# Graph message passing, mixture-of-experts layers and selection of nodes by score

A Trainium2 kernel in Tile, and a series of changes to it. Each change is traced through the code, then its result is given.

The last part, `part4`, walks 49 blocks of 128 nodes, gathers edge rows by indirect DMA, and aggregates them into PSUM tiles named `pa4` through one-hot matrices. Python generators interleave the emission: `tick` resumes each generator at a tick number, `post2` handles one block, and `group` handles the two to four blocks that `GS` assigns to it. A group runs normalisations on VectorE and ScalarE, splits its result into two fp16 halves in `zh4`, transposes them on TensorE, and runs a two-layer FFN through the PSUM pools `pf` and `py`. The list `self.locks` decides which generator may emit next, for instance `chain` for two groups and `ffn` for one. Tile gives each tile its slot at its first write and adds the semaphores, so the emission order has to leave every reused slot free.

## The inputs

The reference program's inputs, by name, type and shape:

~~~text
x: float32 [6250, 256]
src: int32 [100000]
dst: int32 [100000]
edge_weight: float32 [100000]
L0_gnn_W0: float32 [256, 256]
L0_gnn_b0: float32 [256]
L0_gnn_g0: float32 [256]
L0_gnn_beta0: float32 [256]
L0_gnn_W1: float32 [256, 256]
L0_gnn_b1: float32 [256]
L0_gnn_g1: float32 [256]
L0_gnn_beta1: float32 [256]
L0_ffn_Wr: float32 [256, 8]
L0_ffn_br: float32 [8]
L0_ffn_ln_g: float32 [8, 256]
L0_ffn_ln_b: float32 [8, 256]
L0_ffn_W1: float32 [8, 256, 1024]
L0_ffn_b1: float32 [8, 1024]
L0_ffn_W2: float32 [8, 1024, 256]
L0_ffn_b2: float32 [8, 256]
L1_gnn_W_self: float32 [256, 256]
L1_gnn_b_self: float32 [256]
L1_gnn_W_msg: float32 [256, 256]
L1_gnn_b_msg: float32 [256]
L1_gnn_ln_gamma: float32 [256]
L1_gnn_ln_beta: float32 [256]
L1_ffn_attention_mask: float32 [8, 1, 1, 512]
L1_ffn_wr: float32 [256, 1]
L1_ffn_br: float32 [1]
L1_ffn_w1: float32 [256, 1024]
L1_ffn_b1: float32 [1024]
L1_ffn_w2: float32 [1024, 256]
L1_ffn_b2: float32 [256]
~~~

## The kernel

This version passes the check below. Parts that the changes do not touch are left out, as marked.

~~~python
from contextlib import ExitStack
import concourse.bass as bass
import concourse.tile as tile
from concourse import mybir
F32 = mybir.dt.float32
F16 = mybir.dt.float16
I32 = mybir.dt.int32
AF = mybir.ActivationFunctionType
OP = mybir.AluOpType
AX = mybir.AxisListType
PSUM = bass.MemoryType.PSUM
SYNC = mybir.DependencyInfo(mybir.DependencyClass.Sync, mybir.DependencyReason.DATA)
N = 6250
D = 256
E = 100000
P = 128
NB = 49
NPAD = NB * P
SB = 256
NI = 25
R = 18
NR = (E + R - 1) // R
JG = 7
NJG = NB // JG
IC = NI * R
SX = 16.0
SW = 64.0
EPS = 1e-5
FAR = 16384
NE = 8
HID = 1024
TB = 256
REG = NPAD + TB
NBLK = 56
ROW = 2 * D + 8
NPERM = NE * REG + TB
WC1 = 2 * 2 * HID + 24
WCOL = WC1 + 8 * 2 * D + D
C2 = (E + P - 1) // P
KK = N // 2 - 1
LEAD = 7
HOTJ = 5
REST = 42
ATB = 5
PARTS = [0], [1, 2], [3, 4, 5, 6]
PRE = -60
OT = 8
RING = 56
RAW = 16
TAIL = 1, 5
PH = 2
HOLD = 0
FAST = 4
FIN = 3
HOTS = 2
SU = 8.0
WMAX = 30.0
def bc(ap, shape):
    return ap.to_broadcast(shape)
def bc_rows(ap, n):
    return bass.AP(tensor=ap.tensor, offset=ap.offset, ap=[[0, n], [1, ap.shape[1]]])
class K:
    def __init__(self, ctx, tc, A):
        self.ctx, self.tc, self.nc, self.A = ctx, tc, tc.nc, A
        self.ed, self.lin, self.rows = {}, {}, {}
    def pool(self, name, bufs=1, psum=False):
        if psum:
            return self.tc.tile_pool(name=name, bufs=bufs, space=PSUM)
        return self.tc.tile_pool(name=name, bufs=bufs)
    def consts(self):
        nc = self.nc
        cp = self.cp
        def iota(name, shape, pattern, base, cm, dt):
            f = cp.tile(shape, F32, name=name + "f")
            nc.gpsimd.iota(f, pattern=pattern, base=base, channel_multiplier=cm,
                           allow_small_or_imprecise_dtypes=True)
            if dt == F32:
                return f
            h = cp.tile(shape, F16, name=name)
            nc.vector.tensor_copy(h, f)
            return h
# ... lines 82 to 85 left out
        self.identf = cp.tile([P, P], F32, name="identf")
        nc.vector.tensor_scalar(self.identf, jp, 0.0, None, op0=OP.is_equal)
        self.ident = cp.tile([P, P], F16, name="ident")
        nc.vector.tensor_scalar(self.ident, jp, 0.0, None, op0=OP.is_equal)
        self.stri = cp.tile([P, P], F16, name="stri")
        nc.vector.tensor_scalar(self.stri, jp, 0.0, None, op0=OP.is_gt)
        self.itri = cp.tile([P, P], F16, name="itri")
        nc.vector.tensor_scalar(self.itri, jp, 0.0, None, op0=OP.is_ge)
        self.ltf = cp.tile([P, P], F32, name="ltf")
        nc.vector.tensor_scalar(self.ltf, jp, 0.0, None, op0=OP.is_lt)
        self.ones = cp.tile([P, P], F16, name="ones")
        nc.vector.memset(self.ones, 1.0)
        self.mhalf = cp.tile([P, 16], F32, name="mhalf")
        nc.vector.memset(self.mhalf, -0.5)
    def rsqrt(self, out, var, n, eps, scale=1.0):
        nc = self.nc
        t = self.wk.tile([P, n], F32, name=f"rs{n}")
        s2 = 1.0 / (scale * scale)
        nc.vector.tensor_scalar(t, var, s2, eps * s2, op0=OP.mult, op1=OP.add)
        nc.gpsimd.tensor_tensor(out, t, self.mhalf[:, :n], op=OP.pow)
    def norm0(self, g, pool, low):
        nc = self.nc
        rows = slice(g * JG * P, (g + 1) * JG * P)
        xb = pool.tile([P, JG, D], F32, name="xb", bufs=2)
        nc.sync.dma_start(xb, self.A["x"][rows, :].rearrange("(c p) f -> p c f", p=P))
        yield 20
        st = pool.tile([P, JG, 6], F32, name="st0")
        mv = pool.tile([P, JG, 2], F32, name="mv0")
# ... lines 114 to 119 left out
        t = pool.tile([P, JG], F32, name="t0")
        s2 = 1.0 / (SX * SX)
        nc.vector.tensor_scalar(t, mv[:, :, 1], s2, EPS * s2, op0=OP.mult, op1=OP.add)
        rs = pool.tile([P, JG], F32, name="rs0")
# ... lines 124 to 126 left out
        nm = pool.tile([P, JG], F32, name="nm0")
        nc.vector.scalar_tensor_tensor(nm, mv[:, :, 0], -1.0, rs, op0=OP.mult, op1=OP.mult)
        yield 2
        xf = pool.tile([P, JG, D], F32, name="xf", bufs=1)
# ... lines 131 to 138 left out
    def windows(self, pool):
        nc, A = self.nc, self.A
        NH = A["heads"].shape[1]
        hi = pool.tile([P, NH], I32, name="hi")
        nc.sync.dma_start(hi, A["heads"])
        yield
        hb = pool.tile([P, NH], I32, name="hb")
        nc.vector.tensor_scalar(hb, hi, 7, None, op0=OP.arith_shift_right)
        for gs in PARTS:
            js = slice(gs[0] * JG, (gs[-1] + 1) * JG)
            n = js.stop - js.start
            cm = pool.tile([P, n, NH], F16, name=f"cm{n}")
            nc.vector.tensor_tensor(cm, bc(hb[:, None, :], [P, n, NH]), bc(self.jblk[:, js, None], [P, n, NH]), op=OP.is_lt)
            ch = pool.tile([P, n], F16, name=f"ch{n}")
# ... lines 153 to 157 left out
            r0 = pool.tile([P, n], F32, name=f"r0{n}")
            nc.vector.tensor_scalar(r0, pc, -1.0, 0.0, op0=OP.add, op1=OP.max)
            idx = pool.tile([P, n], I32, name=f"idx{n}")
# ... lines 161 to 168 left out
    def bucket_consts(self, big, pool, tmp):
        nc = self.nc
        m = tmp.tile([P, NI], F32, name="im64")
        nc.gpsimd.iota(m, pattern=[[1, NI]], base=-64, channel_multiplier=0, allow_small_or_imprecise_dtypes=True)
        f = tmp.tile([P, SB], F32, name="i256")
        nc.gpsimd.iota(f, pattern=[[1, SB]], base=0, channel_multiplier=0, allow_small_or_imprecise_dtypes=True)
        self.first = pool.tile([P, NI, R], F16, name="first")
# ... lines 176 to 178 left out
        self.iotaI, self.iotaL, self.iotaS, self.iotaD = (
            q.tile([P, n, r], F16, name=s) for q, n, r, s in
# ... lines 181 to 183 left out
    def edges(self, g, pool, late):
# ... lines 185 to 187 left out
        ti = pool.tile([P, JG, R], I32, name="ti")
        tj = pool.tile([P, JG, R], I32, name="tj")
# ... lines 190 to 192 left out
        sl = pool.tile([P, JG, R], F16, name="sl", bufs=2)
        nc.vector.scalar_tensor_tensor(sl, ti, -256.0, src, op0=OP.mult, op1=OP.add)
        dl = pool.tile([P, JG, R], F16, name="dl", bufs=2)
# ... lines 196 to 198 left out
        v = pool.tile([P, JG, R], F32, name="v")
        nc.vector.tensor_tensor(v, tj, bc(self.jblk[:, js, None], [P, JG, R]), op=OP.is_equal)
        yield 2
        sb = pool.tile([P, JG, R], F16, name="sb", bufs=2)
# ... lines 203 to 205 left out
    def bucket(self, g, t, pool, po, pr, late):
# ... lines 207 to 209 left out
        B = pool.tile(full, F16, name="B", bufs=3)
        BS = pool.tile([P, 2 * NI, R], F16, name="BS", bufs=3)
# ... lines 212 to 216 left out
        run = pool.tile([P, NI, R], F16, name="run", bufs=2)
# ... lines 218 to 224 left out
        if late:
            c = pool.tile([P, NI, R], F16, name="cr", bufs=2)
            nc.scalar.copy(c, p)
            yield 3
            u = pool.tile([P, NI, R], F16, name="u", bufs=2)
            nc.gpsimd.tensor_tensor(u, c, B, op=OP.mult)
            yield 5
        else:
            u = pool.tile([P, NI, R], F16, name="u", bufs=2)
            nc.vector.tensor_tensor(u, p, B, op=OP.mult)
        rk = pool.tile([P, R], F16, name="rk", bufs=2)
# ... lines 236 to 238 left out
        oh = pool.tile([P, P, R], F16, name="oh", bufs=2)
# ... lines 240 to 253 left out
    def flag1(self, pool, ps):
        nc = self.nc
        t = pool.tile([P, NI, NB], F16, name="fgt")
        c = pool.tile([P, 1], F32, name="fgc")
        nc.vector.tensor_scalar(t, self.slD, 0.0, None, op0=OP.is_gt)
        nc.vector.tensor_reduce(c, t, op=OP.add, axis=AX.XY)
        ch = pool.tile([P, 1], F16, name="fgh")
        nc.vector.tensor_copy(ch, c)
        pf = ps()
        nc.tensor.matmul(pf, self.ones, ch, start=True, stop=True)
        nc.vector.tensor_scalar(self.fl1, pf, float(E), None, op0=OP.is_equal)
    def split(self, out_hi, out_lo, src, scale, tmp):
        nc = self.nc
        nc.vector.tensor_scalar(out_hi, src, scale, None, op0=OP.mult)
        nc.vector.scalar_tensor_tensor(out_lo, src, scale, out_hi, op0=OP.mult, op1=OP.subtract)
    def lin_weights(self, pool, tmp, name, scale):
        nc = self.nc
        w = self.A[name]
        n = w.shape[1]
        f = tmp.tile([P, 2, n], F32, name="lw" + str(n))
        nc.sync.dma_start(f, w.rearrange("(k p) n -> p k n", p=P))
        yield 12
        h = self.lin[name] = pool.tile([P, 2, 2, n], F16, name="h_" + name)
        self.split(h[:, :, 0, :], h[:, :, 1, :], f, scale, tmp)
    def row2(self, pool, tmp, names, scale):
        nc = self.nc
        n = self.A[names[0]].shape[1]
        f = tmp.tile([2, n], F32, name="rf")
        nc.sync.dma_start(f, bc_rows(self.A[names[0]], 2))
        if len(names) > 1:
            g = tmp.tile([2, n], F32, name="rg")
# ... lines 285 to 288 left out
        hi = tmp.tile([2, n], F16, name="rhi")
        lo = tmp.tile([2, n], F16, name="rlo")
        self.split(hi, lo, f, scale, tmp)
        yield 3
        r = self.rows[names[0]] = pool.tile([P, n], F16, name="r_" + names[0])
        nc.vector.memset(r, 0.0)
        d = tmp.tile([2, n], F16, name="rd")
# ... lines 296 to 298 left out
    def vec(self, pool, name):
        t = pool.tile([P, self.A[name].shape[1]], F32, name="v_" + name)
        self.nc.sync.dma_start(t, bc_rows(self.A[name], P))
        return t
    def setup(self, big, tw):
        nc, A = self.nc, self.A
        self.Rb0 = big.tile([P, 8], F32, name="Rb0")
        nc.vector.tensor_scalar(self.Rb0, self.jblk[:, 0:8], float(REG), None, op0=OP.mult)
        self.Rb = big.tile([P, 8], F32, name="Rb")
        nc.vector.tensor_copy(self.Rb, self.Rb0)
        z = tw.tile([P, ROW], F32, name="zrow")
# ... lines 310 to 315 left out
        self.Wr = big.tile([P, 2, 8], F32, name="Wr")
# ... lines 317 to 324 left out
        t = tw.tile([P, NE, 12], F32, name="ebgs")
# ... lines 326 to 334 left out
    def mp_psum(self, ctx):
        self.pt = ctx.enter_context(self.pool("pt", 2, True))
        self.pu = ctx.enter_context(self.pool("pu", 2, True))
        self.px = ctx.enter_context(self.pool("px", 1, True))
    def bank(self, n, shape, dt=F32):
        t = self.pt.tile([P, 2, SB], F32, name="pa") if n == 2 else self.px.tile([P, 2, SB], F32, name=f"q{n}")
# ... lines 341 to 352 left out
    def p4_pools(self, ctx):
        self.pa = ctx.enter_context(self.pool("pa", 2, True))
        self.p4 = ctx.enter_context(self.pool("p4", 1, True))
        self.px = ctx.enter_context(self.pool("px4", 1, True))
        self.pf = ctx.enter_context(self.pool("pf", 2, True))
        self.py = ctx.enter_context(self.pool("py", 1, True))
        self.w4 = ctx.enter_context(self.pool("w4", 1))
    def hots(self, i, g):
        nc = self.nc
        js = slice(g * JG, (g + 1) * JG)
        w = min(SB, NPAD - i * SB)
        d = self.wa.tile([P, P, JG], F16, name="dm")
        nc.vector.tensor_tensor(d, bc(self.slD[:, i, None, js], [P, P, JG]), self.iotaD, op=OP.is_equal)
        s = self.wa.tile([P, SB, JG], F16, name="sm")
        nc.vector.tensor_tensor(s[:, 0:w], bc(self.slS[:, i, None, js], [P, w, JG]), self.iotaS[:, 0:w], op=OP.is_equal)
        return d, s
    def build(self, i, g, d, s):
# ... lines 370 to 372 left out
        at = self.wa.tile([P, JG, SB], F16, name="at", bufs=ATB)
        for t in range(JG):
            if t % 2 == 0:
                p = self.pt.tile([P, 2, SB], F32, name="pa")
# ... lines 377 to 382 left out
    def apply(self, i, j, first, last, at, xhl, extra, acc):
        nc = self.nc
        for h in range(min(2, NB - 2 * i)):
            w = at[:, j % JG, h * P:(h + 1) * P]
            nc.tensor.matmul(acc[h][:, 0:D], w, xhl[:, j, 0:D], start=first, stop=last and not extra,
                             skip_group_check=True)
            nc.tensor.matmul(acc[h][:, 0:D + extra], w, xhl[:, j, D:2 * D + extra], start=False, stop=last,
                             skip_group_check=True)
    def halves(self, u):
        nc, wp = self.nc, self.wp
        uh = wp.tile([P, 2, D], F16, name="uh")
        nc.scalar.copy(uh[:, 0, :], u)
        nc.gpsimd.tensor_sub(uh[:, 1, :], u, uh[:, 0, :])
        return uh
    def tr(self, uh):
        nc = self.nc
        pT = self.bank(0, (2, 2, P), F16)
        for a in range(2):
            for k in range(2):
                nc.tensor.transpose(pT[:, a, k, :], uh[:, a, k * P:(k + 1) * P], self.ident)
        return pT
    def tr_out(self, pT):
        uT = self.wp.tile([P, 2, 2, P], F16, name="uT")
        self.nc.scalar.copy(uT, pT)
        return uT
    def linear(self, uT, W, brow):
        nc = self.nc
        ph = self.bank(1, (D,))
        nc.tensor.matmul(ph, self.ones, brow, start=True, stop=False)
        for k in range(2):
            for a, b in ((0, 0), (0, 1), (1, 0)):
                nc.tensor.matmul(ph, uT[:, a, k, :], W[:, k, b, :], start=False, stop=(k == 1 and a == 1))
        return ph
    def stats(self, ph, eps, s=""):
        nc, wp = self.nc, self.wp
        st = wp.tile([P, 6], F32, name="st" + s)
        mv = wp.tile([P, 2], F32, name="mv" + s)
        nc.vector.bn_stats(st, ph)
        nc.vector.bn_aggr(mv, st)
        t = wp.tile([P, 1], F32, name="ve" + s)
        nc.vector.tensor_scalar(t, mv[:, 1:2], eps, None, op0=OP.add)
        return t, mv
    def spread(self, todo, n, gen, slots):
        for k in slots:
            todo.setdefault(n + k, []).append(gen)
    def run_todo(self, todo, n=None):
        for m in (sorted(todo) if n is None else [n]):
            for f in todo.pop(m, []):
                next(f, None)
    SLOTS_A = (-12, 9, 11, 13, 15, 17, 26, 28, 30, 32, 35)
    SLOTS_B = (-12, 2, 4, 12, 14, 18, 22, 25, 30, 33, 38, 41, 44, 47, 52, 56, 60, 64, 69, 73, 80, 84, 92, 93)
    def graph(self, big, ewx):
# ... lines 435 to 439 left out
        self.Ew = ew.tile([P, NB, 2 * R], I32, name="Ew")
# ... lines 441 to 450 left out
        pr0 = lambda: self.bank(2, (NI, R))
        def steps(gen, k=999):
            for _ in range(k):
                if next(gen, None) is None:
                    break
# ... lines 456 to 487 left out
        def builds():
            todo = [(i, j // JG) for p, i, j in tiles if j % JG == 0]
            hot = [self.hots(*todo.pop(0))]
            for p, i, j in tiles:
                if j % JG == 0:
                    b = self.build(i, j // JG, *hot.pop())
                if j % JG == HOTJ and todo:
                    hot.append(self.hots(*todo.pop(0)))
                ats[i, j // JG] = next(b)
                yield
# ... lines 498 to 500 left out
        for n, (p, i, j) in enumerate(tiles):
# ... lines 502 to 505 left out
            if j == parts[p][0]:
                acc = [self.pu.tile([P, D + 2], F32, name=f"acc{h}") for h in range(2)]
# ... lines 508 to 518 left out
        def load(k):
            if k < NI * NJG:
                i, g = divmod(k, NJG)
                w = min(SB, NPAD - i * SB)
                at = self.wa.tile([P, JG, SB], F16, name="at", bufs=ATB)
                nc.sync.dma_start(at[:, :, 0:w], self.AT[i, :, g * JG:(g + 1) * JG, 0:w])
                ats[i, g] = at
# ... lines 526 to 528 left out
        for k in range(NI * NB):
            n = n0 + k
            i, j = divmod(k, NB)
            if j == 0:
                acc = [self.pu.tile([P, D + 2], F32, name=f"acc{h}") for h in range(2)]
# ... lines 534 to 546 left out
    def partial(self, blk, acc, p):
        t = self.wa.tile([P, D + 1], F32, name="par", bufs=4)
        self.nc.scalar.copy(t, acc[:, 0:D + 1])
        yield 2
        self.nc.sync.dma_start(self.PART[p, blk * P:(blk + 1) * P, :], t)
    def post_a(self, blk, acc, part=False):
        nc, wp = self.nc, self.wp
        xin = wp.tile([P, D], F32, name="xin")
        nc.sync.dma_start(xin, self.X0F[blk * P:(blk + 1) * P, :])
        if part:
            pa = [wp.tile([P, D + 1], F32, name="xr", bufs=2 * len(PARTS) - 2) for _ in PARTS[1:]]
# ... lines 558 to 564 left out
        dg = wp.tile([P, 1], F32, name="dg")
# ... lines 566 to 568 left out
        u = wp.tile([P, D], F32, name="u")
# ... lines 570 to 581 left out
        rs = wp.tile([P, 1], F32, name="rs")
        nc.gpsimd.tensor_tensor(rs, t, self.mhalf[:, :1], op=OP.pow)
        yield
        hn = wp.tile([P, D], F32, name="hn")
# ... lines 586 to 590 left out
        hh = wp.tile([P, D], F32, name="h")
        nc.scalar.activation(hh, hn, AF.Silu)
        nc.scalar.activation(self.x1hl[:, blk, 0:D], hh, AF.Copy, scale=SX)
        hs = wp.tile([P, D], F32, name="hs")
# ... lines 595 to 597 left out
    def post_b(self, blk, acc):
        nc, wp = self.nc, self.wp
        rows = slice(blk * P, (blk + 1) * P)
        h1 = wp.tile([P, D], F32, name="xin")
        nc.sync.dma_start(h1, self.H1F[rows, :])
        xr = wp.tile([P, D + 1], F32, name="xr", bufs=2 * len(PARTS) - 2)[:, 0:D]
        nc.sync.dma_start(xr, self.A["x"][rows, :])
        yield
        u = wp.tile([P, D], F32, name="u")
# ... lines 607 to 618 left out
        rs = wp.tile([P, 1], F32, name="rs")
        nc.gpsimd.tensor_tensor(rs, t, self.mhalf[:, :1], op=OP.pow)
        yield
        hn = wp.tile([P, D], F32, name="hn")
# ... lines 623 to 627 left out
        hh = wp.tile([P, D], F32, name="h")
        nc.scalar.activation(hh, hn, AF.Silu)
        yield
        x1 = wp.tile([P, D], F32, name="x1")
# ... lines 632 to 636 left out
        rs = wp.tile([P, 1], F32, name="rsb")
        nc.gpsimd.tensor_tensor(rs, t, self.mhalf[:, :1], op=OP.pow)
        yield
        nm = wp.tile([P, 1], F32, name="nm")
        nc.vector.scalar_tensor_tensor(nm, mv[:, 0:1], -1.0, rs, op0=OP.mult, op1=OP.mult)
        xt = wp.tile([P, D], F32, name="xt")
# ... lines 643 to 645 left out
        rs = wp.tile([P, 1], F32, name="rsc")
# ... lines 647 to 652 left out
        xT = wp.tile([P, 2, P], F32, name="xT")
        nc.scalar.copy(xT, pX)
        rs2 = wp.tile([P, 1], F32, name="rs2")
        nc.vector.tensor_scalar(rs2, rs, SX, None, op0=OP.mult)
        nm = wp.tile([P, 1], F32, name="nmc")
        nc.vector.scalar_tensor_tensor(nm, mv[:, 0:1], -1.0, rs2, op0=OP.mult, op1=OP.mult)
        xn = wp.tile([P, D], F32, name="xn")
# ... lines 660 to 665 left out
        rf = wp.tile([P, ROW // 2], F32, name="row", bufs=3)
# ... lines 667 to 669 left out
        lg = wp.tile([P, 8], F32, name="lg")
        nc.vector.tensor_tensor(lg, pr[:, 0:8], self.br, op=OP.add)
        m8 = wp.tile([P, 8], F32, name="m8")
        nc.vector.max(m8, lg)
        i8 = wp.tile([P, 8], mybir.dt.uint32, name="i8")
        nc.vector.max_index(i8, m8, lg)
        e2 = wp.tile([P, 2], F32, name="e2")
        nc.vector.tensor_copy(e2, i8[:, 0:2])
        oh = wp.tile([P, 2, 8], F32, name="oh")
        nc.vector.tensor_tensor(oh, bc(e2[:, :, None], [P, 2, 8]), bc(self.jblk[:, None, 0:8], [P, 2, 8]), op=OP.is_equal)
        M = wp.tile([P, 8], F16, name="M")
        nc.vector.tensor_tensor(M, oh[:, 0], oh[:, 1], op=OP.add)
        dl = wp.tile([P, 1], F32, name="dl")
# ... lines 683 to 686 left out
        th = wp.tile([P, 1], F32, name="th")
        nc.scalar.activation(th, dl, AF.Tanh, scale=0.5)
        yield
        t8 = wp.tile([P, 8], F32, name="t8")
# ... lines 691 to 693 left out
        pf = wp.tile([P, 2], F32, name="pf")
        nc.vector.tensor_reduce(pf, oh, op=OP.add, axis=AX.X)
        pi = wp.tile([P, 2], I32, name="pi", bufs=3)
# ... lines 697 to 702 left out
        for k in range(2):
# ... lines 704 to 709 left out
            if len(self.scat) > 1:
                self.tc.add_manual_dep(st.ins, self.scat[-2].ins.name, SYNC, reason="one scatter at a time may be open")
            self.scat.append(st)
        yield
    def prep_experts(self):
        nc, A, pool = self.nc, self.A, self.we
        for e in range(NE):
            for k in range(2):
                f = pool.tile([P, HID], F32, name="ef")
                nc.sync.dma_start(f, A["ew1"][e, k * P:(k + 1) * P, :])
                yield
                h = pool.tile([P, 2, HID], F16, name="eh")
# ... lines 722 to 724 left out
            for c in range(2):
                f = pool.tile([P, 4, D], F32, name="ef")
                nc.sync.dma_start(f, A["ew2"][e, c * 4 * P:(c + 1) * 4 * P, :].rearrange("(k p) f -> p k f", p=P))
                yield
                h = pool.tile([P, 4, 2, D], F16, name="eh")
# ... lines 730 to 733 left out
    def block_map(self, pool, ps):
        nc = self.nc
        z = pool.tile([P, ROW], F32, name="zrow2")
        nc.gpsimd.memset(z, 0.0)
        ri = pool.tile([P, 8], I32, name="rbi")
# ... lines 739 to 742 left out
        cnt = pool.tile([P, 8], F32, name="cnt")
        nc.vector.tensor_sub(cnt, self.Rb, self.Rb0)
        ci = pool.tile([P, 8], I32, name="ci")
        nc.vector.tensor_scalar(ci, cnt, float(TB - 1), None, op0=OP.add)
        nc.vector.tensor_scalar(ci, ci, 8, None, op0=OP.arith_shift_right)
        nb = pool.tile([P, 8], F32, name="nb")
        nc.vector.tensor_copy(nb, ci)
        cu = pool.tile([P, 8], F32, name="cu")
        one = pool.tile([P, 8], F32, name="one8")
# ... lines 752 to 754 left out
        ge = pool.tile(full, F32, name="ge")
        nc.vector.tensor_tensor(ge, bc(self.iotaB[:, :, None], full), bc(cu[:, None, :], full), op=OP.is_ge)
        eb = pool.tile([P, NBLK], F32, name="eb")
        nc.vector.tensor_reduce(eb, ge, op=OP.add, axis=AX.X)
        nc.vector.tensor_tensor(ge, ge, bc(nb[:, None, :], full), op=OP.mult)
        ex = pool.tile([P, NBLK], F32, name="ex")
        nc.vector.tensor_reduce(ex, ge, op=OP.add, axis=AX.X)
        past = pool.tile([P, NBLK], F32, name="past")
        nc.vector.tensor_scalar(past, eb, float(NE), None, op0=OP.is_ge)
        ro = pool.tile([P, NBLK], F32, name="ro")
# ... lines 765 to 767 left out
        d = pool.tile([P, NBLK], F32, name="rd")
# ... lines 769 to 771 left out
        self.ebf = self.cp.tile([P, NBLK], F32, name="ebf")
        nc.vector.tensor_scalar(self.ebf, eb, float(NE - 1), None, op0=OP.min)
        self.ebi = self.cp.tile([P, NBLK], I32, name="ebi")
        nc.vector.tensor_copy(self.ebi, self.ebf)
        self.roi = self.cp.tile([P, NBLK], I32, name="roi")
        nc.vector.tensor_copy(self.roi, ro)
    def experts(self):
        nc, tc = self.nc, self.tc
        W, XR, XT, HH, IDX, WT = {}, {}, {}, {}, {}, {}
        def load(b):
            if b >= NBLK:
                return
            e = nc.sync.value_load(self.ebi[0:1, b:b + 1], min_val=0, max_val=NE - 1)
            r = nc.sync.value_load(self.roi[0:1, b:b + 1], min_val=0, max_val=NE * REG)
            XR[b] = self.wx.tile([P, 2, ROW // 2], F32, name="xrw", bufs=4)
            nc.sync.dma_start(XR[b], self.PERM[bass.ds(r, TB), :].rearrange("(m p) c -> p m c", p=P))
            for n, (o, m) in enumerate(((0, WC1), (WC1, WCOL))):
                w = self.wx.tile([P, (m - o) // 2], F32, name=f"wt{n}", bufs=3)
                W[b, n] = w.bitcast(F16)
                nc.sync.dma_start(w, self.WPK[bass.ds(e, 1), :, o // 2:m // 2].rearrange("e p c -> p (e c)"))
        def turn(b):
# ... lines 793 to 796 left out
            pT = self.pt.tile([P, 2, 2, TB], F16, name="pT")
# ... lines 798 to 802 left out
            XT[b] = self.wx.tile([P, 2, 2, TB], F16, name="xT", bufs=2)
            gb = W[b, 0][:, 4 * HID + 16:WC1].bitcast(F32)
            xe = self.wx.tile([P, 2, TB], F32, name="xe")
# ... lines 806 to 813 left out
            s = self.wx.tile([P, 2], F32, name="sel")
            nc.vector.tensor_scalar(s, e1, self.ebf[:, b:b + 1], None, op0=OP.is_equal)
            d = self.wx.tile([P, 2], F32, name="wd")
            nc.vector.tensor_sub(d, w1, w2)
            nc.vector.tensor_mul(d, d, s)
            WT[b] = self.wx.tile([P, 2], F32, name="wtok", bufs=3)
            nc.vector.tensor_add(WT[b], d, w2)
            z = self.wx.tile([P, 2], F32, name="zt")
# ... lines 822 to 824 left out
            IDX[b] = self.wx.tile([P, 2], I32, name="ti", bufs=3)
            nc.vector.tensor_scalar(IDX[b], z, -1.0, None, op0=OP.add)
        def hidden(b):
            w = W[b, 0]
            bias = w[:, 4 * HID:WC1].bitcast(F32)
            HH[b] = self.wx.tile([P, 2, 8, TB], F16, name="hh", bufs=2)
            for c in range(0, 8, 2):
                ph = self.ph.tile([P, 2, TB], F32, name="ph")
                hf = self.wx.tile([P, 2, TB], F32, name="hf", bufs=3)
# ... lines 834 to 845 left out
        def out(b):
            w, hh = W[b, 1], HH[b]
            for m in range(2):
                py = self.py.tile([P, D], F32, name="py")
# ... lines 850 to 855 left out
                y = self.wx.tile([P, D], F32, name="yo", bufs=4)
# ... lines 857 to 874 left out
    def prep4(self):
        nc, A, b4, tw = self.nc, self.A, self.b4, self.tw4
        self.srci = b4.tile([P, C2], I32, name="srci")
        nc.sync.dma_start(self.srci, A["src2"])
        yield
        di = tw.tile([P, C2], I32, name="di")
        nc.sync.dma_start(di, A["dst2"])
        wf = tw.tile([P, C2], F32, name="wf")
        nc.sync.dma_start(wf, A["w2"])
        yield
        self.dstf = b4.tile([P, C2], F32, name="dstf")
        nc.vector.tensor_copy(self.dstf, di)
        self.w8 = b4.tile([P, C2], F32, name="w8")
# ... lines 888 to 891 left out
        self.fb1 = b4.tile([P, 8], F32, name="fb1")
# ... lines 893 to 898 left out
        self.Wsm = b4.tile([P, 4, D], F32, name="Wsm")
        for k, (w, s) in enumerate((("wst", SW), ("wmt", SW / SU))):
            f = tw.tile([P, 2, D], F32, name="wmf")
# ... lines 902 to 904 left out
        self.F1 = b4.tile([P, 2, 2, HID], F16, name="F1")
        self.F2 = b4.tile([P, 8, 2, D], F16, name="F2")
        for src, dst, k, c in (("fw1", self.F1, 2, 1), ("fw2", self.F2, 8, 4)):
            w = A[src].rearrange("(k p) n -> p k n", p=P)
            for o in range(0, k, c):
                f = tw.tile([P, c, w.shape[2]], F32, name=f"f{src}")
# ... lines 911 to 914 left out
        f = tw.tile([P, P, OT], F32, name="iof")
        nc.gpsimd.iota(f, pattern=[[1, P], [0, OT]], base=0, channel_multiplier=0, allow_small_or_imprecise_dtypes=True)
        self.iotaO = b4.tile([P, P, OT], F16, name="iotaO")
# ... lines 918 to 920 left out
        self.ws = b4.tile([P, NB], F32, name="ws")
        self.mask = b4.tile([P, NB], F32, name="mask")
    def norm2(self):
        nc = self.nc
        self.wk = self.w2
        for g in range(NB // JG):
            rows = slice(g * JG * P, (g + 1) * JG * P)
            xb = self.w2.tile([P, JG, D], F32, name="xb2", bufs=3)
            nc.sync.dma_start(xb, self.X1F[rows, :].rearrange("(c p) f -> p c f", p=P))
            st = self.w2.tile([P, JG, 6], F32, name="st2")
            mv = self.w2.tile([P, JG, 2], F32, name="mv2")
# ... lines 932 to 934 left out
            rs = self.w2.tile([P, JG], F32, name="rs2")
            self.rsqrt(rs, mv[:, :, 1], JG, EPS, SX)
            nm = self.w2.tile([P, JG], F32, name="nm2")
            nc.vector.scalar_tensor_tensor(nm, mv[:, :, 0], -1.0, rs, op0=OP.mult, op1=OP.mult)
            xf = self.w2.tile([P, JG, D], F32, name="xf2", bufs=2)
# ... lines 940 to 943 left out
    def chunk_range(j):
        import math
        per = E * P / N
        def slack(m):
            t = min(max(m * P / N, 0.0), 1.0)
            return 4.2 * math.sqrt(E * t * (1 - t)) + 32
        lo = max(0, math.floor((per * j - slack(j)) / P))
        hi = min(C2, math.ceil((per * (j + 1) + slack(j + 1)) / P))
        return lo, hi
    def flag2(self, pool):
        nc = self.nc
        rng = [self.chunk_range(j) for j in range(NB)]
        lo = pool.tile([P, C2], F32, name="clo")
        hi = pool.tile([P, C2], F32, name="chi")
        runs = []
        for c in range(C2):
# ... lines 960 to 962 left out
            if runs and runs[-1][2] == v:
                runs[-1][1] = c + 1
            else:
                runs.append([c, c + 1, v])
        for n, (a, b, v) in enumerate(runs):
# ... lines 968 to 988 left out
        c = pool.tile([P, 1], F32, name="fc2")
        nc.vector.tensor_reduce(c, lo, op=OP.add, axis=AX.X)
        ch = pool.tile([P, 1], F16, name="fh2")
        nc.vector.tensor_copy(ch, c)
        yield
        pf = self.pk.tile([P, 1], F32, name="pc")
        nc.tensor.matmul(pf, self.ones, ch, start=True, stop=True)
        yield
        self.fl2 = self.cp.tile([P, 1], I32, name="fl2")
        nc.vector.tensor_scalar(self.fl2, pf, float(C2 * P), None, op0=OP.is_equal)
    def rsq(self, out, v, n):
        nc = self.nc
        i = self.w4.tile([P, n], I32, name=f"rqi{n}", bufs=2)
# ... lines 1002 to 1007 left out
        s = self.w4.tile([P, n], F32, name=f"rqs{n}", bufs=2)
# ... lines 1009 to 1016 left out
    def pace(self, d):
        return d * (TAIL[0] if self.tail else 1)
    def hurry(self, gen):
        for d in gen:
            yield max(1, (d or 1) // self.speed)
    def held(self):
        while self.hold:
            yield 1
    def acquire(self, name, n=1):
        while self.locks.count(name) >= n:
            yield 1
        self.locks.append(name)
    def at(self, todo, n, gen):
        todo.setdefault(n, []).append(gen)
    def tick(self, todo, n):
        assert not todo or min(todo) >= n
        for gen in todo.pop(n, []):
            d = next(gen, None)
            if d:
                self.at(todo, n + d, gen)
    GS = [4] * 10 + [3, 2, 2, 2]
    def part4(self, agg=None):
        nc = self.nc
        self.locks, self.tail, self.hold, self.selected, self.speed = [], False, False, False, 1
        psum = lambda: self.pa.tile([P, D], F32, name="pa4")[:, 0:64]
        blocks = []
        for g, n in enumerate(self.GS):
            G = {"g": g, "n": n, "done": 0, "b0": sum(self.GS[:g])}
            blocks += [(G, q) for q in range(n)]
        if agg is not None:
            for j, (G, q) in enumerate(blocks):
                if q == 0:
                    gen = self.group(G)
                    next(gen)
                u = self.w4.tile([P, D], F32, name="u4", bufs=2)
                nc.sync.dma_start(u, agg[j * P:(j + 1) * P, 0:D])
# ... lines 1053 to 1055 left out
                if q == G["n"] - 1:
                    for _ in gen:
                        pass
            for _ in self.select(self.w4, psum, lambda: True):
                pass
            with self.pool("fs") as fs:
# ... lines 1062 to 1069 left out
        def gathers(upto):
            while nxt[0] < min(upto, C2):
                c = nxt[0]
                raw[c] = wr.tile([P, D], F32, name="raw", bufs=RAW)
                nc.gpsimd.indirect_dma_start(out=raw[c], out_offset=None, in_=self.XN2,
                                             in_offset=bass.IndirectOffsetOnAxis(ap=self.srci[:, c:c + 1], axis=0))
                nxt[0] += 1
        def weighted(upto):
            while nxt[1] < min(upto, C2):
                c = nxt[1]
                gathers(c + RAW)
                t, w, f = wr.tile([P, 2, D], F16, name="rows", bufs=RING), self.w8[:, c:c + 1], raw.pop(c)
                nc.scalar.activation(t[:, 0, :], f, AF.Copy, scale=w)
                nc.vector.scalar_tensor_tensor(t[:, 1, :], f, w, t[:, 0, :], op0=OP.mult, op1=OP.subtract)
                ring[c] = t
                nxt[1] += 1
        hot = {}
        def onehots():
            for j in range(NB):
                lo, hi = rng[j]
                dr = self.w4.tile([P, 32], F16, name="dr", bufs=3)
                nc.vector.tensor_scalar(dr[:, 0:hi - lo], self.dstf[:, lo:hi], float(-P * j), None, op0=OP.add)
                for c0 in range(lo, hi, OT):
                    T = min(OT, hi - c0)
                    d = self.w4.tile([P, P, OT], F16, name="d4", bufs=HOTS + 2)
                    nc.vector.tensor_tensor(d[:, :, 0:T], bc(dr[:, None, c0 - lo:c0 - lo + T], [P, P, T]),
                                            self.iotaO[:, :, 0:T], op=OP.is_equal)
                    hot[j, c0] = d
                    yield
# ... lines 1099 to 1103 left out
        for j, (G, q) in enumerate(blocks):
            if q == 0:
                gen = self.hurry(self.group(G))
                next(gen)
            lo, hi = rng[j]
            nhi = rng[j + 1][1] if j + 1 < NB else C2
            pa = self.pa.tile([P, D], F32, name="pa4")
            end = n + hi - lo
            self.hold = j >= NB - HOLD
            self.speed = 2 if j >= NB - FAST else 1
            self.at(todo, n, self.post2(G, q, pa, hi - lo + 2))
            if q == G["n"] - 1:
                self.at(todo, end + 12, gen)
            for c in range(lo, hi):
                if (c - lo) % OT == 0:
# ... lines 1119 to 1126 left out
        wctx.close()
        self.tail, self.hold = True, False
        done = lambda g: all(G.get("y") for G, q in blocks[g * JG:(g + 1) * JG])
        with self.pool("fs") as fs:
            self.at(todo, n, self.select(self.w4, psum, lambda: all(G.get("ws") for G, q in blocks)))
            self.at(todo, n, self.finish(fs, lambda: self.selected, done))
            while todo:
                self.tick(todo, n)
                n += 1
    def post2(self, G, q, agg, wait=1):
        nc, w4 = self.nc, self.w4
        j = G["b0"] + q
        xu = w4.tile([P, 2, D], F32, name="xu4", bufs=2)
        nc.sync.dma_start(xu[:, 0, :], self.XN2[j * P:(j + 1) * P, :])
        yield wait
        nc.scalar.copy(xu[:, 1, :], agg)
        yield 3
        yield from self.acquire("px")
        pT = self.px.tile([P, 4, P], F32, name="pT")
        for k in range(4):
            nc.tensor.transpose(pT[:, k, :], xu[:, k // 2, k % 2 * P:k % 2 * P + P], self.identf)
        yield 3
        yield from self.acquire("xT", 2)
        xT = w4.tile([P, 4, P], F32, name="xT4", bufs=2)
        nc.scalar.copy(xT, pT)
        self.locks.remove("px")
        yield 4
        if q % 2 == 0:
            yield from self.acquire("ph", PH)
            G["ph"].append(self.p4.tile([P, 2, D], F32, name="ph4", bufs=PH))
        while len(G["ph"]) <= q // 2:
            yield 1
        ph = G["ph"][q // 2][:, q % 2, :]
        nc.tensor.matmul(ph, self.ones, self.rows["bself"], start=True, stop=False, skip_group_check=True)
        for k in range(4):
            nc.tensor.matmul(ph, xT[:, k, :], self.Wsm[:, k, :], start=False, stop=(k == 3), skip_group_check=True)
        self.locks.remove("xT")
        yield 5
        nc.vector.bn_stats(G["st"][:, q, :], ph)
        yield 2
        nc.vector.bn_aggr(G["mv"][:, q, :], G["st"][:, q, :])
        G["done"] += 1
    def group(self, G):
        nc, w4 = self.nc, self.w4
        n, b0 = G["n"], G["b0"]
        G["ph"] = []
        G["st"] = w4.tile([P, 4, 6], F32, name="st4", bufs=3)
        G["mv"] = w4.tile([P, 4, 2], F32, name="mv4", bufs=3)
        yield
        half = [slice(q, min(q + 2, n)) for q in range(0, n, 2)]
        sc = SX * SW
        while G["done"] < n:
            yield 1
        yield from self.acquire("chain", 2)
        x2 = w4.tile([P, 4, D], F32, name="x2g", bufs=2)
        nc.sync.dma_start(x2[:, 0:n, :], self.X1F[b0 * P:(b0 + n) * P, :].rearrange("(c p) f -> p c f", p=P))
        v = w4.tile([P, 4], F32, name="v4", bufs=2)
        nc.vector.tensor_scalar(v[:, 0:n], G["mv"][:, 0:n, 1], EPS * sc * sc, None, op0=OP.add)
        yield 1
        rs = w4.tile([P, 4], F32, name="r4", bufs=2)
        yield from self.rsq(rs[:, 0:n], v[:, 0:n], n)
        nm = w4.tile([P, 4], F32, name="nm4", bufs=2)
        nc.vector.scalar_tensor_tensor(nm[:, 0:n], G["mv"][:, 0:n, 0], -1.0, rs[:, 0:n], op0=OP.mult, op1=OP.mult)
        yield 2
        hn = w4.tile([P, 4, D], F32, name="hn4", bufs=2)
        for q in range(n):
            nc.scalar.activation(hn[:, q, :], G["ph"][q // 2][:, q % 2, :], AF.Identity, bias=nm[:, q:q + 1],
                                 scale=rs[:, q:q + 1])
            if q % 2 or q == n - 1:
                self.locks.remove("ph")
            yield 1
        yield 1
# ... lines 1199 to 1206 left out
        st = w4.tile([P, 4, 6], F32, name="st5", bufs=2)
        mv = w4.tile([P, 4, 2], F32, name="mv5", bufs=2)
# ... lines 1209 to 1216 left out
        yield 1
        s2 = 1.0 / (SX * SX)
        nc.vector.tensor_scalar(v[:, 0:n], mv[:, 0:n, 1], s2, EPS * s2, op0=OP.mult, op1=OP.add)
        yield 1
        rs = w4.tile([P, 4], F32, name="r5", bufs=2)
        yield from self.rsq(rs[:, 0:n], v[:, 0:n], n)
        nm = w4.tile([P, 4], F32, name="nm5", bufs=2)
        nc.vector.scalar_tensor_tensor(nm[:, 0:n], mv[:, 0:n, 0], -1.0, rs[:, 0:n], op0=OP.mult, op1=OP.mult)
        yield 10
        z = w4.tile([P, 4, D], F32, name="z4", bufs=2)
# ... lines 1227 to 1230 left out
        yield from self.acquire("zh", 3)
        zh = w4.tile([P, 4, 2, D], F16, name="zh4", bufs=3)
        nc.scalar.copy(zh[:, 0:n, 0, :], zz)
        yield 2
        for i in half:
            nc.vector.tensor_tensor(zh[:, i, 1, :], z[:, i], zh[:, i, 0, :], op=OP.subtract)
            yield 2
        for q in range(n):
            nc.vector.scalar_tensor_tensor(z[:, q, :], z[:, q, :], 1.0 / SX, self.wrv, op0=OP.mult, op1=OP.mult,
# ... lines 1240 to 1242 left out
        wy = w4.tile([P, 4], F32, name="wy4", bufs=6)
        nc.vector.tensor_scalar(wy[:, 0:n], self.ws[:, b0:b0 + n], 1.0 / SW, None, op0=OP.mult)
        G["ws"] = True
        nc.vector.tensor_scalar(rs[:, 0:n], rs[:, 0:n], 1.0 / SX, 1.0, op0=OP.mult, op1=OP.add)
        nc.vector.tensor_scalar(nm[:, 0:n], nm[:, 0:n], 1.0 / SX, None, op0=OP.mult)
        yield 6
        for q in range(n):
            nc.scalar.activation(hn[:, q, :], x2[:, q, :], AF.Identity, bias=nm[:, q:q + 1], scale=rs[:, q:q + 1])
            yield 1
        nc.sync.dma_start(self.BASE[b0 * P:(b0 + n) * P, :].rearrange("(c p) f -> p c f", p=P), h)
        self.locks.remove("chain")
        zT = w4.tile([P, 2, 2, 4 * P], F16, name="zT4")
        yield from self.acquire("ffn")
        for q in range(0, n, 2):
            m = min(2, n - q)
            yield from self.acquire("px")
            pT = self.px.tile([P, 4, P], F32, name="pT").rearrange("p a b -> p (a b)").bitcast(F16)
            pT = pT.rearrange("p (a k c) -> p a k c", a=2, k=2)
            for e in range(m):
                for a in range(2):
                    for k in range(2):
                        nc.tensor.transpose(pT[:, a, k, e * P:(e + 1) * P], zh[:, q + e, a, k * P:(k + 1) * P], self.ident)
            yield 2
            nc.scalar.copy(zT[:, :, :, q * P:(q + m) * P], pT[:, :, :, 0:m * P])
            self.locks.remove("px")
            yield 1
        self.locks.remove("zh")
        N4 = n * P
        hh = w4.tile([P, 2, 8, 4 * P], F16, name="hh4")
        pf, hf = {}, {}
        for c in range(10):
            if c < 8:
                pf[c] = self.pf.tile([P, 4 * P], F32, name="pf4")
                m = 0
                for k in range(2):
                    for a, b in ((0, 0), (0, 1), (1, 0)):
# ... lines 1279 to 1281 left out
                        if m == 3:
                            yield self.pace(2)
                            yield from self.held()
            if c >= 2:
                nc.vector.tensor_sub(hh[:, 1, c - 2, 0:N4], hf[c - 2][:, 0:N4], hh[:, 0, c - 2, 0:N4])
            if 1 <= c < 9:
                hf[c - 1] = w4.tile([P, 4 * P], F32, name="hf4", bufs=2)
# ... lines 1289 to 1293 left out
        for q in range(n):
            py = self.py.tile([P, D], F32, name="py4")
            nc.tensor.matmul(py, self.ones, self.rows["fb2"], start=True, stop=False)
            for c in range(8):
                for a, b in ((0, 0), (0, 1), (1, 0)):
                    nc.tensor.matmul(py, hh[:, a, c, q * P:(q + 1) * P], self.F2[:, c, b, :], start=False,
                                     stop=(c == 7 and a == 1))
                if c % 2:
                    yield self.pace(2)
                    yield from self.held()
            y = w4.tile([P, D], F32, name="yw4", bufs=2)
            nc.scalar.activation(y, py, AF.Copy, scale=wy[:, q:q + 1])
            nc.sync.dma_start(self.YW[(b0 + q) * P:(b0 + q + 1) * P, :], y)
        self.locks.remove("ffn")
        G["y"] = True
    def select(self, pool, psum, ready):
        nc = self.nc
        big = -3.0e38
        shl = pool.tile([P, 8, 15], I32, name="shl")
        i16 = pool.tile([P, 15], I32, name="si16")
# ... lines 1314 to 1316 left out
        def to_float(bits, key, n):
            s = pool.tile([P, n], I32, name=f"sb{n}")
            nc.vector.tensor_scalar(s, key, 31, -1, op0=OP.arith_shift_right, op1=OP.bitwise_xor)
            nc.vector.tensor_scalar(s, s, -2 ** 31, None, op0=OP.bitwise_or)
            nc.vector.tensor_tensor(bits, s, key, op=OP.bitwise_xor)
        th0 = pool.tile([P, 15], I32, name="sth0")
        to_float(th0, shl[:, 0, :], 15)
        one = pool.tile([P, NB], F32, name="sone")
        nc.vector.memset(one, 1.0)
        v = pool.tile([P, 1], F32, name="sv")
        nc.vector.tensor_scalar(v, self.pidx, float(N - (NB - 1) * P), None, op0=OP.is_lt)
        nb = pool.tile([P, 1], F32, name="snb")
        nc.vector.tensor_scalar(nb, v, -big, big, op0=OP.mult, op1=OP.add)
        while not ready():
            yield 1
        self.tail = False
        w = pool.tile([P, NB], F32, name="sws")
        nc.vector.tensor_copy(w, self.ws)
        last = w[:, NB - 1:NB]
        nc.vector.tensor_scalar(last, last, v, nb, op0=OP.mult, op1=OP.add)
        kb = pool.tile([P, 1], I32, name="skb")
        full = [P, 15, NB]
        for r in range(8):
# ... lines 1340 to 1342 left out
            else:
                th = pool.tile([P, 15], I32, name="sth")
                nc.vector.tensor_tensor(th, shl[:, r, :], bc(kb, [P, 15]), op=OP.bitwise_xor)
            cm = pool.tile(full, F16, name="scm")
            nc.vector.tensor_tensor(cm, bc(w[:, None, :], full), bc(th.bitcast(F32)[:, :, None], full), op=OP.is_ge)
            ct = pool.tile([P, 15], F16, name="sct")
# ... lines 1349 to 1352 left out
            ok = pool.tile([P, 15], F32, name="sok")
            m = pool.tile([P, 1], F32, name="sm")
            nc.vector.tensor_scalar(ok, pc[:, 0:15], float(KK), 0.0, op0=OP.is_ge, op1=OP.add, accum_out=m)
            mi = pool.tile([P, 1], I32, name="smi")
            nc.vector.tensor_copy(mi, m)
            if r == 0:
                nc.vector.tensor_scalar(mi, mi, sh, None, op0=OP.logical_shift_left)
                to_float(kb, mi, 1)
            else:
                nc.vector.scalar_tensor_tensor(kb, mi, sh, kb, op0=OP.logical_shift_left, op1=OP.bitwise_xor)
            yield TAIL[1]
        t = kb.bitcast(F32)
        gt = pool.tile([P, NB], F32, name="sgt")
        nc.vector.tensor_scalar(gt, w, t, None, op0=OP.is_gt)
        eq = pool.tile([P, NB], F16, name="seq")
        nc.vector.tensor_scalar(eq, w, t, None, op0=OP.is_equal)
        c1 = pool.tile([P, 1], F32, name="sc1")
        nc.vector.tensor_reduce(c1, gt, op=OP.add, axis=AX.X)
        c2 = pool.tile([P, 1], F16, name="sc2")
# ... lines 1372 to 1374 left out
        need = pool.tile([P, 1], F32, name="sneed")
# ... lines 1376 to 1378 left out
        inc = pool.tile([P, NB], F32, name="sinc")
# ... lines 1380 to 1384 left out
        ok = pool.tile([P, NB], F32, name="sok2")
# ... lines 1386 to 1389 left out
    def finish(self, pool, ready, done):
        nc, out = self.nc, self.A["out"]
        t = {}
        def load(g):
            rows = slice(g * JG * P, (g + 1) * JG * P)
            bs = pool.tile([P, JG, D], F32, name=f"bs{g % (NJG - 1)}")
            nc.sync.dma_start(bs, self.BASE[rows, :].rearrange("(c p) f -> p c f", p=P))
            yw = pool.tile([P, JG, D], F32, name=f"yw{g % (NJG - 1)}")
            nc.sync.dma_start(yw, self.YW[rows, :].rearrange("(c p) f -> p c f", p=P))
            t[g] = bs, yw
# ... lines 1400 to 1426 left out
    def slow_agg(self, row, col, table, weighted):
        nc, tc = self.nc, self.tc
        with self.pool("sl", 1) as q, self.pool("slp", 1, True) as ps:
            z = q.tile([P, 10, 260], F32, name="z")
# ... lines 1431 to 1433 left out
            trash = q.tile([P, 1], F32, name="trash")
            nc.vector.tensor_scalar(trash, self.pidx, float(NPAD), None, op0=OP.add)
            with tc.For_i(0, C2 * P, P) as e:
                ri = q.tile([P, 1], I32, name="ri")
                ci = q.tile([P, 1], I32, name="ci")
                nc.sync.dma_start(ri, self.A[row][bass.ds(e, P), :])
                nc.sync.dma_start(ci, self.A[col][bass.ds(e, P), :])
                g = q.tile([P, 260], F32, name="g")
# ... lines 1442 to 1444 left out
                if weighted:
                    w = q.tile([P, 1], F32, name="w")
                    nc.sync.dma_start(w, self.A["wf"][bass.ds(e, P), :])
                    nc.vector.tensor_scalar(g[:, 0:D], g[:, 0:D], w[:, 0:1], None, op0=OP.mult)
                cur = q.tile([P, 260], F32, name="cur")
                nc.gpsimd.indirect_dma_start(out=cur, out_offset=None, in_=self.AGG,
                                             in_offset=bass.IndirectOffsetOnAxis(ap=ri[:, 0:1], axis=0))
                rf = q.tile([P, 1], F32, name="rf")
                nc.vector.tensor_copy(rf, ri)
                pt = ps.tile([P, P], F32, name="spt")
                nc.tensor.transpose(pt, rf.to_broadcast([P, P]), self.identf)
                eq = q.tile([P, P], F32, name="eq")
                nc.vector.tensor_scalar(eq, pt, rf[:, 0:1], None, op0=OP.is_equal)
                pv = ps.tile([P, 260], F32, name="spv")
                nc.tensor.matmul(pv[:, 0:D + 1], eq, g[:, 0:D + 1], start=True, stop=True)
                nc.vector.tensor_add(cur[:, 0:D + 1], cur[:, 0:D + 1], pv[:, 0:D + 1])
                sc = q.tile([P, P], F32, name="sc")
                dup = q.tile([P, 1], F32, name="dup")
                nc.vector.tensor_mul(sc, eq, self.ltf)
                nc.vector.tensor_reduce(dup, sc, op=OP.max, axis=AX.X)
                t1 = q.tile([P, 1], F32, name="t1")
                nc.vector.tensor_sub(t1, trash, rf)
                nc.vector.tensor_mul(t1, t1, dup)
                oi = q.tile([P, 1], I32, name="oi")
# ... lines 1469 to 1471 left out
    def slow_posts(self, post):
        for b in range(NB):
            acc = self.wp.tile([P, D + 1], F32, name="sacc")
            self.nc.sync.dma_start(acc, self.AGG[b * P:(b + 1) * P, 0:D + 1])
            for _ in post(b, acc):
                pass
def body(tc, A):
    with ExitStack() as ctx:
# ... lines 1480 to 1494 left out
        with ExitStack() as c1:
            big = c1.enter_context(k.pool("big"))
            k.wa = c1.enter_context(k.pool("wa", 2))
            k.x0hl = big.tile([P, NB, 2 * D + 2], F16, name="x0hl")
            k.slS = big.tile([P, NI, NB], F16, name="slS")
            k.slD = big.tile([P, NI, NB], F16, name="slD")
            k.inv = big.tile([P, NB], F32, name="inv")
            k.fl1 = cp.tile([P, 1], I32, name="fl1")
            with ExitStack() as c2:
                k.mp_psum(c2)
                def second():
                    bx1 = c2.enter_context(k.pool("bx1"))
                    k.x1hl = bx1.tile([P, NB, 2 * D], F16, name="x1hl")
                    k.wp = c2.enter_context(k.pool("wp", 2))
                    k.spacer = k.wp.tile([P, 1], F32, name="spacer", bufs=1)
                    k.we = c2.enter_context(k.pool("we", 2))
# ... lines 1511 to 1527 left out
        with ExitStack() as c1:
            b4 = k.b4 = c1.enter_context(k.pool("b4"))
            with ExitStack() as c2:
                k.tw4 = c2.enter_context(k.pool("tw4"))
                k.wx = c2.enter_context(k.pool("wx", 2))
                k.trash2 = cp.tile([P, 2], F32, name="trash2")
# ... lines 1534 to 1594 left out
def kernel(**inputs):
# ... lines 1596 to 1600 left out
    for name, a in layout(inputs).items():
        a = _np.ascontiguousarray(a)
        arrays[f"in_{name}_dram"] = a
        aps[name] = nc.dram_tensor(f"in_{name}_dram", a.shape, mybir.dt.from_np(a.dtype), kind="ExternalInput").ap()
    aps["out"] = nc.dram_tensor("out_0_dram", (N, D), F32, kind="ExternalOutput").ap()
# ... lines 1606 to 1610 left out
~~~

## The check

Each version is built for the chip and then run in the instruction-level simulator with its race detector on. The run must end, and the outputs must be finite and agree with the reference within bounds. A version can fail by a data race (a PSUM bank conflict among them), a semaphore race, a deadlock, NaN or inf, wrong values, a read of memory that it has not written, or a refusal by the build. The simulator fills memory that was never written with NaN and refuses most reads of bytes that still belong to an earlier tile. Tile gives a tile its slot at its first write; tiles of one tag take their slots in the order in which the code first writes them, while other ready work may be reordered; a deadlock over slots is found when the kernel is built.

## Change 1, to the kernel above

This one passes the check and is taken as given; some later changes start from it.

~~~diff
--- before.py
+++ after.py
@@ -47,10 +47,9 @@
 OT = 8
 RING = 56
 RAW = 16
-TAIL = 1, 5
+TAIL = 1, 8
 PH = 2
 HOLD = 0
-FAST = 4
 FIN = 3
 HOTS = 2
 SU = 8.0
@@ -1016,9 +1015,6 @@
             y = out
     def pace(self, d):
         return d * (TAIL[0] if self.tail else 1)
-    def hurry(self, gen):
-        for d in gen:
-            yield max(1, (d or 1) // self.speed)
     def held(self):
         while self.hold:
             yield 1
@@ -1037,7 +1033,7 @@
     GS = [4] * 10 + [3, 2, 2, 2]
     def part4(self, agg=None):
         nc = self.nc
-        self.locks, self.tail, self.hold, self.selected, self.speed = [], False, False, False, 1
+        self.locks, self.tail, self.hold, self.selected = [], False, False, False
         psum = lambda: self.pa.tile([P, D], F32, name="pa4")[:, 0:64]
         blocks = []
         for g, n in enumerate(self.GS):
@@ -1103,14 +1099,13 @@
         weighted(rng[0][1])
         for j, (G, q) in enumerate(blocks):
             if q == 0:
-                gen = self.hurry(self.group(G))
+                gen = self.group(G)
                 next(gen)
             lo, hi = rng[j]
             nhi = rng[j + 1][1] if j + 1 < NB else C2
             pa = self.pa.tile([P, D], F32, name="pa4")
             end = n + hi - lo
             self.hold = j >= NB - HOLD
-            self.speed = 2 if j >= NB - FAST else 1
             self.at(todo, n, self.post2(G, q, pa, hi - lo + 2))
             if q == G["n"] - 1:
                 self.at(todo, end + 12, gen)
~~~

## Change 2, on top of change 1

~~~diff
--- before.py
+++ after.py
@@ -47,7 +47,7 @@
 OT = 8
 RING = 56
 RAW = 16
-TAIL = 1, 8
+TAIL = 2, 8
 PH = 2
 HOLD = 0
 FIN = 3
@@ -1223,19 +1223,19 @@
         for q in range(n):
             nc.scalar.activation(z[:, q, :], x2[:, q, :], AF.Identity, bias=nm[:, q:q + 1], scale=rs[:, q:q + 1])
             yield 1
-        yield from self.acquire("zh", 3)
-        zh = w4.tile([P, 4, 2, D], F16, name="zh4", bufs=3)
+        zh = w4.tile([P, 4, 2, D], F16, name="zh4", bufs=2)
         nc.scalar.copy(zh[:, 0:n, 0, :], zz)
         yield 2
         for i in half:
             nc.vector.tensor_tensor(zh[:, i, 1, :], z[:, i], zh[:, i, 0, :], op=OP.subtract)
             yield 2
+        sc1 = w4.tile([P, D], F32, name="scr4")
         for q in range(n):
-            nc.vector.scalar_tensor_tensor(z[:, q, :], z[:, q, :], 1.0 / SX, self.wrv, op0=OP.mult, op1=OP.mult,
+            nc.vector.scalar_tensor_tensor(sc1, z[:, q, :], 1.0 / SX, self.wrv, op0=OP.mult, op1=OP.mult,
                                            accum_out=self.ws[:, b0 + q:b0 + q + 1])
             yield 1 + q % 2
         nc.vector.tensor_scalar(self.ws[:, b0:b0 + n], self.ws[:, b0:b0 + n], self.brv[:, 0:1], None, op0=OP.add)
-        wy = w4.tile([P, 4], F32, name="wy4", bufs=6)
+        wy = w4.tile([P, 4], F32, name="wy4", bufs=3)
         nc.vector.tensor_scalar(wy[:, 0:n], self.ws[:, b0:b0 + n], 1.0 / SW, None, op0=OP.mult)
         G["ws"] = True
         nc.vector.tensor_scalar(rs[:, 0:n], rs[:, 0:n], 1.0 / SX, 1.0, op0=OP.mult, op1=OP.add)
@@ -1261,7 +1261,6 @@
             nc.scalar.copy(zT[:, :, :, q * P:(q + m) * P], pT[:, :, :, 0:m * P])
             self.locks.remove("px")
             yield 1
-        self.locks.remove("zh")
         N4 = n * P
         hh = w4.tile([P, 2, 8, 4 * P], F16, name="hh4")
         pf, hf = {}, {}
~~~

The change doubles `pace` in the tail, drops the `zh` lock and cuts `zh4` to two buffers and `wy4` to three, and sends the weighted product to `scr4` instead of `z`. Two things are to be checked: whether a group's transposes of `zh4` are emitted before the group two later writes it, and whether its reads of `wy4` are emitted before the group three later writes it.

`GS` ends in 3, 2, 2, 2, so group 10 closes with block 42 and group 13 with block 48. `chunk_range` gives blocks 43 to 48 a total of 130 chunks, one tick each by `end = n + hi - lo`. Group 13 thus copies into `zh4` about 121 ticks after group 10, nine being saved by its shorter loops. This is the tightest stretch.

From its `zh4` copy, group 10 yields 2, 4, 4, 6 and 3, then takes `ffn`, which group 9, 71 ticks ahead, gave up at its own tick 88. Transposes yield 6. With `pace` doubled from about tick 42, the hidden yields add about 39 and the twelve output yields 48. Group 10 thus drops `ffn` by about tick 112, and group 11's transposes are emitted there, ahead of tick 121. Two buffers suffice.

The last reader of `wy4` is `nc.scalar.activation(y, py, AF.Copy, scale=wy[:, q:q + 1])`. Group 10 emits its last one by about tick 112, and group 13 writes `wy4` at about 128. A group writes `scr4` within 4 ticks, while group ends lie at least 37 apart.

Verdict: it passes the check.

Result: the version passed the check.

## Change 3, on top of change 2

~~~diff
--- before.py
+++ after.py
@@ -49,7 +49,7 @@
 RAW = 16
 TAIL = 2, 8
 PH = 2
-HOLD = 0
+HOLD = 3
 FIN = 3
 HOTS = 2
 SU = 8.0
~~~

The change sets `HOLD` to 3, so that the FFN loops in `group` wait in `held` while the last three blocks are issued. Two things are to be checked: whether the groups that write `zh4` during the wait need no more than its two buffers, and whether the groups that write `wy4` before the `ffn` holder's last read of its own tile need no more than three.

`self.hold = j >= NB - HOLD` is true for blocks 46, 47 and 48, which take 22, 21 and 16 chunks. The group A inside the FFN keeps `ffn` until those 59 ticks are over, then runs with `pace(2)` at 4. `self.locks.remove("chain")` stands before `acquire("ffn")`, so groups B and C write `zh4` and stop at `ffn`, with their transposes unemitted. Both buffers are taken. The last four group ends lie 37 to 48 chunks apart. A has up to 80 ticks left after block 48, and group D, at least 39 ticks after it, emits `nc.scalar.copy(zh[:, 0:n, 0, :], zz)` while A is in its output loop.

On ScalarE that copy precedes A's `nc.scalar.activation(y, py, AF.Copy, scale=wy[:, q:q + 1])`, and the Trainium skill's PSUM page calls that queue strict FIFO. A's next `py4` tile needs the single `py` buffer, which that activation must read first. B's transposes follow A's matmuls on TensorE. The copy waits for B, B for A's matmul, the matmul for the activation, and the activation for the copy.

A, B and C fill the three `wy4` buffers, and D needs a fourth. D writes it after its `zh4` copy, so `zh4` blocks first.

Verdict: it deadlocks.

Result: the version deadlocked.

~~~text
DeadlockException: Deadlock detected!
Tile zh4_57360 (needed by I-57361, InstTensorCopy from kernel.py::1227) is waiting for a slot of tag 'zh4' (without tag= or offset=, a tile's tag is its name) of pool 'w4' (bufs=2); all of that tag's slots are held by zh4_56912, zh4_57149.
Tile py4_57365 (needed by I-57366, InstMatmult from kernel.py::1290) is waiting for a slot of tag 'py4' (without tag= or offset=, a tile's tag is its name) of pool 'py' (bufs=1); all of that tag's slots are held by py4_57313.
If the tiles on a line above must be live at the same time, raise bufs= for their tag or give some of them another tag.
  line 1600, in kernel: with tile.TileContext(nc) as tc:
~~~

## Change 4, on top of change 2

~~~diff
--- before.py
+++ after.py
@@ -1223,7 +1223,8 @@
         for q in range(n):
             nc.scalar.activation(z[:, q, :], x2[:, q, :], AF.Identity, bias=nm[:, q:q + 1], scale=rs[:, q:q + 1])
             yield 1
-        zh = w4.tile([P, 4, 2, D], F16, name="zh4", bufs=2)
+        yield from self.acquire("zh", 3)
+        zh = w4.tile([P, 4, 2, D], F16, name="zh4", bufs=3)
         nc.scalar.copy(zh[:, 0:n, 0, :], zz)
         yield 2
         for i in half:
@@ -1261,6 +1262,7 @@
             nc.scalar.copy(zT[:, :, :, q * P:(q + m) * P], pT[:, :, :, 0:m * P])
             self.locks.remove("px")
             yield 1
+        self.locks.remove("zh")
         N4 = n * P
         hh = w4.tile([P, 2, 8, 4 * P], F16, name="hh4")
         pf, hf = {}, {}
@@ -1275,7 +1277,6 @@
                         m += 1
                         if m == 3:
                             yield self.pace(2)
-                            yield from self.held()
             if c >= 2:
                 nc.vector.tensor_sub(hh[:, 1, c - 2, 0:N4], hf[c - 2][:, 0:N4], hh[:, 0, c - 2, 0:N4])
             if 1 <= c < 9:
@@ -1294,7 +1295,6 @@
                                      stop=(c == 7 and a == 1))
                 if c % 2:
                     yield self.pace(2)
-                    yield from self.held()
             y = w4.tile([P, D], F32, name="yw4", bufs=2)
             nc.scalar.activation(y, py, AF.Copy, scale=wy[:, q:q + 1])
             nc.sync.dma_start(self.YW[(b0 + q) * P:(b0 + q + 1) * P, :], y)
~~~

The change brings back the `zh` lock with a count of three and three `zh4` buffers, and removes both `held` waits from the FFN loops, leaving `wy4` at three buffers. Two things are to be checked: whether `zh` is released only after a group's last read of `zh4` is emitted, and whether a group's reads of `wy4` are emitted before the group three later writes it.

`yield from self.acquire("zh", 3)` stands before the first write of `zh4`. The only readers after the `tensor_tensor` subtractions are the transposes, and `self.locks.remove("zh")` follows the loop that emits them all. At most three groups therefore have unread `zh4` tiles, against three buffers, and a fourth group waits as a generator without emitting its copy. With `HOLD` at 0, `j >= NB - HOLD` is false for every `j` up to 48, so the two removed `held` calls never yielded.

For `wy4`, groups 10 and 13 lie closest. Blocks 43 to 48 give 24, 24, 23, 22, 21 and 16 chunks, so group 13 reaches `zh4` about 121 ticks after group 10, its loops being nine ticks shorter, and writes `wy4` at about 128. Group 10 spends 19 ticks before `ffn`, which group 9 left by about tick 17, and 6 in its transposes. With `pace` doubled from about tick 42, its hidden yields add about 39 and its twelve output yields 48, so its last `scale=wy[:, q:q + 1]` is emitted by about tick 112. That frees one of the three buffers before the new tile is written.

Verdict: it passes the check.

Result: the version passed the check.

## Change 5, on top of change 1

~~~diff
--- before.py
+++ after.py
@@ -1230,12 +1230,13 @@
         for i in half:
             nc.vector.tensor_tensor(zh[:, i, 1, :], z[:, i], zh[:, i, 0, :], op=OP.subtract)
             yield 2
+        sc1 = w4.tile([P, D], F32, name="scr4")
         for q in range(n):
-            nc.vector.scalar_tensor_tensor(z[:, q, :], z[:, q, :], 1.0 / SX, self.wrv, op0=OP.mult, op1=OP.mult,
+            nc.vector.scalar_tensor_tensor(sc1, z[:, q, :], 1.0 / SX, self.wrv, op0=OP.mult, op1=OP.mult,
                                            accum_out=self.ws[:, b0 + q:b0 + q + 1])
             yield 1 + q % 2
         nc.vector.tensor_scalar(self.ws[:, b0:b0 + n], self.ws[:, b0:b0 + n], self.brv[:, 0:1], None, op0=OP.add)
-        wy = w4.tile([P, 4], F32, name="wy4", bufs=6)
+        wy = w4.tile([P, 4], F32, name="wy4", bufs=3)
         nc.vector.tensor_scalar(wy[:, 0:n], self.ws[:, b0:b0 + n], 1.0 / SW, None, op0=OP.mult)
         G["ws"] = True
         nc.vector.tensor_scalar(rs[:, 0:n], rs[:, 0:n], 1.0 / SX, 1.0, op0=OP.mult, op1=OP.add)
~~~

The change writes the weighted product to a new tile `scr4` instead of back into `z`, and cuts `wy4` from six buffers to three. Two things are to be checked: whether each group emits all its writes of the single-buffered `scr4` before another group first writes it, and whether a group's reads of `wy4` are emitted before the group three later writes it.

`sc1` is written once per `q` by `nc.vector.scalar_tensor_tensor`, with `1 + q % 2` yielded after each write. Four blocks give 1, 2 and 1 between the first and last write, a span of 4 ticks. The closest group ends are blocks 46 and 48, with 21 and 16 chunks between them, or 37 ticks. Groups stopped at `acquire("zh", 3)` leave one per `remove("zh")`, and those removals lie inside `ffn`, a whole FFN apart. One group's writes to `scr4` are thus all emitted before another's first, and the sums go to `self.ws`.

`wy4` is closest between groups 10 and 13, six blocks or 130 chunks apart, of which the shorter loops save 12. After its `wy4` write, group 10 yields 6 and 3, takes `ffn`, and yields 6 in its transposes. With `TAIL[0]` at 1, the hidden yields add 28 and the twelve output yields 24. Its last `scale=wy[:, q:q + 1]` is emitted at tick 67; group 13 writes its tile at 118. Group 9, 69 ticks ahead, needs 76 and has left `ffn` by tick 7, before group 10 takes it at tick 9.

Verdict: it passes the check.

Result: the version passed the check.
